# A change to a kernel

A Trainium2 kernel in raw Bass. Each change is traced through the code before it is run; then its result is given, and at the end why.

## The inputs

From the reference program:

~~~python
kernel_name = 'mk_cond_resid_d2_seqx_r8_b74d69'
_drawn_inputs = setup_inputs
def setup_inputs(seed: int=0):
    np.random.seed(seed)
    _w = jnp.asarray
    def _rec_inputs():
        import jax
        import jax.numpy as jnp
        _rk = jax.random.key(seed)
        x = -7.109e-05 + 0.9999 * jax.random.normal(jax.random.fold_in(_rk, 1), (64, 32, 512), jnp.float32)
        _lenS = 32 - jax.random.randint(jax.random.fold_in(_rk, 7), (64,), 0, max(1, 32 // 4) + 1, jnp.int32)
        _lenS2 = 32 - jax.random.randint(jax.random.fold_in(_rk, 8), (64,), 0, max(1, 32 // 4) + 1, jnp.int32)
        itok_B_0_15 = jax.random.randint(jax.random.fold_in(_rk, 11), (64,), 0, 16, jnp.int32)
        itok_B_0_23 = jax.random.randint(jax.random.fold_in(_rk, 12), (64,), 0, 24, jnp.int32)
        return (x, itok_B_0_15, itok_B_0_23)
    x, itok_B_0_15, itok_B_0_23 = _rec_inputs()
    def _L0_cond_setup():
        import jax, jax.numpy as jnp
        import numpy as np
        MAX_LORAS = 16
        IN, OUT = (512, 512)
        B, S = (8, 256)
        key = jax.random.key(seed)
        k1, k2, k3 = jax.random.split(key, 3)
        x = jax.random.normal(k1, (B, S, IN), dtype=jnp.float32)
        adapter_ids = jax.random.randint(k2, (B,), 0, MAX_LORAS)
        weight = jax.random.normal(k3, (MAX_LORAS, OUT, IN), dtype=jnp.float32) * 0.02
        return {'x': x, 'adapter_ids': adapter_ids, 'weight': weight}
    _L0_cond_all = _L0_cond_setup()
    _L0_cond_in = {k: v for k, v in _L0_cond_all.items() if k in ('weight',)}
    del _L0_cond_all
    def _L1_cond_setup():
        import jax, jax.numpy as jnp
        import numpy as np
        R = 16
        ALPHA = 32
        SCALING = ALPHA / R
        SLOTS = 32
        IN_F = 512
        OUT_F = 512
        B, T = (8, 128)
        key = jax.random.key(seed)
        k1, k2, k3, k4, k5, k6 = jax.random.split(key, 6)
        x = jax.random.normal(k1, (B, T, IN_F), dtype=jnp.float32)
        adapter_mapping = jax.random.randint(k2, (B,), 0, SLOTS, dtype=jnp.int32)
        W = jax.random.normal(k3, (OUT_F, IN_F), dtype=jnp.float32) * 0.02
        b = jax.random.normal(k4, (OUT_F,), dtype=jnp.float32) * 0.02
        lora_As = jax.random.normal(k5, (SLOTS, IN_F, R), dtype=jnp.float32) * 0.02
        lora_Bs = jax.random.normal(k6, (SLOTS, R, OUT_F), dtype=jnp.float32) * 0.02
        return {'x': x, 'adapter_mapping': adapter_mapping, 'W': W, 'b': b, 'lora_As': lora_As, 'lora_Bs': lora_Bs}
    _L1_cond_all = _L1_cond_setup()
    _L1_cond_in = {k: v for k, v in _L1_cond_all.items() if k in ('W', 'b', 'lora_As', 'lora_Bs')}
    del _L1_cond_all
    return {'x': x, 'itok_B_0_15': itok_B_0_15, 'itok_B_0_23': itok_B_0_23, 'L0_cond_weight': _L0_cond_in['weight'], 'L1_cond_W': _L1_cond_in['W'], 'L1_cond_b': _L1_cond_in['b'], 'L1_cond_lora_As': _L1_cond_in['lora_As'], 'L1_cond_lora_Bs': _L1_cond_in['lora_Bs']}
def setup_inputs(seed=0):
    import zlib
    import numpy as np
    out = dict(_drawn_inputs(seed))
    spreads = {}
    factors = {'L1_cond_b': 3.658}
    for name, (base, spread) in spreads.items():
        noise = np.random.default_rng([zlib.crc32(name.encode()), seed]).standard_normal(out[name].shape)
        drawn = base * np.exp(spread * noise) if base else spread * noise
        out[name] = jnp.asarray(drawn.astype(out[name].dtype))
    for name, factor in factors.items():
        out[name] = (out[name] * factor).astype(out[name].dtype)
    return out
~~~

## The kernel

This version passes the check below. Parts that the changes do not touch are left out, as marked.

~~~python
import concourse.bass as bass
from concourse import mybir
from contextlib import ExitStack
B, T, D = 64, 32, 512
NA, SLOTS, R = 16, 32, 16
SCALING = 2.0
P = 128
C = D // P
G = P // T
TILES = B // G
PAIRS = TILES // 2
HALF = P // 2
IDS, ID, SLOT, LT, IOTA, K4, BROW, ONE = 0, 64, 65, 66, 130, 258, 274, 306
NPLAN = ONE + B
P32, P16, ODD, EVEN, MASK, IDENT = 0, 1, 2, 3, 4, 260
NCONST = IDENT + P
CAPS = (8, 7, 6, 6, 5, 5, 5, 4, 4, 4, 4, 4, 4, 4, 4, 4)
GAP = max(CAPS)
DUMP = B + GAP
COLS = DUMP + GAP
WIDE = GAP * T
LAG = 2
def widest(v):
    return CAPS[v]
T_ROW, T_LORA, T_ADAPTER_OF, T_ADAPTER, T_TO, T_FROM, T_COUNT, T_REDO = 0, 64, 128, 192, 208, 224, 240, 256
NTABLE = 257
PLAN_DIAG, PLAN_PLACE, PLAN_ALL = 11, 16, 19
NW, NB, NO = 7, 4, 3
STAGE = 3
W1_ITEM = 2
PIECES = ((0, 2), (2, 2), (4, 2), (6, 2), (8, 2), (10, 2), (12, 2), (14, 1), (15, 1))
TURN_BANKS = 5
RAW_BY_DVE = (9, 11, 13, 15)
RANKS_AT_ONCE = 4
RANK_BY_DVE = tuple(r for r in range(B // 2) if r // RANKS_AT_ONCE % 2 == 1)
def item(v):
    return v if v < W1_ITEM else v + 1
def window_of(i):
    return i if i < W1_ITEM else i - 1
def ranks_for(v):
    return min(B, sum(CAPS[:v + 1]))
def up_to(n, chosen):
    return sum(k < n for k in chosen)
def piece_of(i):
    return max(k for k, (first, n) in enumerate(PIECES) if first <= i)
def two_adapter_layers(nc, x, meta, weights, w1, bias, lora_a, lora_b, consts, out):
    f32, f32r, i32 = mybir.dt.float32, mybir.dt.float32r, mybir.dt.int32
    ALU, ACT, AX = mybir.AluOpType, mybir.ActivationFunctionType, mybir.AxisListType
    ctx = ExitStack()
    with ctx:
        def sb(name, shape, dt=f32):
            return ctx.enter_context(nc.sbuf_tensor(name, shape, dt))
        def sem(name):
            return ctx.enter_context(nc.semaphore(name))
        cst = sb("cst", [P, NCONST])
        warm = sb("warm", [P, 2 * P])
        ident = cst[:, IDENT:IDENT + P]
# ... lines 58 to 74 left out
        w_raw = sb("w_raw", [P, NW, C, D])
        w1_hi = sb("w1_hi", [P, C, D], f32r)
        w1_lo = sb("w1_lo", [P, C, D], f32r)
        xx = sb("xx", [P, C, COLS * T])
        x_all = sb("x_all", [P, C, B * T])
        redo_x = x_all[:, :, 0:P + C * R]
        own = sb("own", [P, 2, C, 2, 2 * P], f32r)
        a_raw = sb("a_raw", [P, 2, D])
        a_parts = sb("a_parts", [P, C, 2, 2, HALF], f32r)
        b_raw = sb("b_raw", [P, NB, D])
        b_hi = sb("b_hi", [P, 2, D], f32r)
        b_lo = sb("b_lo", [P, 2, D], f32r)
        h_low = sb("h_low", [HALF, 2 * P])
        h_sum = sb("h_sum", [HALF, 2 * P])
        h_all = sb("h_all", [HALF, 2 * P])
        h_own = sb("h_own", [HALF, 2 * P])
        h_parts = sb("h_parts", [P, 2 * P], f32r)
        bias_sb = sb("bias_sb", [P, D])
        o_tok = sb("o_tok", [P, NO, D])
        PA = ctx.enter_context(nc.psum_tensor("PA", [P, C, D], f32))
        PB = ctx.enter_context(nc.psum_tensor("PB", [P, C, D], f32))
        Hb, S = PB[:, 2, :], PB[:, 3, :]
        h_by = Hb.rearrange("p (j s t) -> p j s t", j=2, s=2)
        a_by = S.rearrange("p (c j r) -> p c j r", c=C, j=2)
        bc_ps = PB[0:B, 2, 0:2 * B]
        table_ps = PB[0:1, 3, 0:NTABLE]
        rows_ps = PB[:, 2, 2 * B:2 * B + TILES]
        lora_ps = PB[:, 2, 2 * B + TILES:2 * B + 3 * TILES]
        s_cst, s_meta, s_bias = sem("s_cst"), sem("s_meta"), sem("s_bias")
        w_in = [sem(f"w_in{k}") for k in range(NW)]
        w_first = sem("w_first")
        x_in = [sem(f"x_in{k}") for k in range(len(PIECES))]
        a_in = [sem(f"a_in{k}") for k in range(2)]
        b_in = [sem(f"b_in{k}") for k in range(NB)]
        o_out = [sem(f"o_out{k}") for k in range(NO)]
        o_last = sem("o_last")
        s_plan, caps_ready = sem("s_plan"), sem("caps_ready")
        bc_ready, tables_ps_ready, rows_ps_ready, lora_ps_ready = [
            sem(n) for n in ("bc_ready", "tables_ps_ready", "rows_ps_ready", "lora_ps_ready")]
        table_ready, rows_ready, lora_rows_ready, redo_ready = [
            sem(n) for n in ("table_ready", "rows_ready", "lora_rows_ready", "redo_ready")]
        pads_ready, w_diag, warm_ready = sem("pads_ready"), sem("w_diag"), sem("warm_ready")
        w1_hi_ready, w1_lo_ready = sem("w1_hi_ready"), sem("w1_lo_ready")
        x_turned, raw_by_act, raw_by_dve = sem("x_turned"), sem("raw_by_act"), sem("raw_by_dve")
        ranks_by_act, ranks_by_dve = sem("ranks_by_act"), sem("ranks_by_dve")
        mm_half, x1_ready = sem("mm_half"), sem("x1_ready")
        own_hi_ready, own_lo_ready = sem("own_hi_ready"), sem("own_lo_ready")
        a_turned, a_hi_ready, a_lo_ready = sem("a_turned"), sem("a_hi_ready"), sem("a_lo_ready")
        b_hi_ready, b_lo_ready = sem("b_hi_ready"), sem("b_lo_ready")
        h_done, h_own_ready, h_hi_ready, h_lo_ready = sem("h_done"), sem("h_own_ready"), sem("h_hi_ready"), sem("h_lo_ready")
        h_low_ready, h_sum_ready, h_all_ready = sem("h_low_ready"), sem("h_sum_ready"), sem("h_all_ready")
        tile_done, o_ready = sem("tile_done"), sem("o_ready")
        redo_in, redo_turned, redo_xa, redo_x1_ps, redo_x1, redo_h_ps, redo_h, redo_y_ps, redo_o, redo_out, redo_next, redo_seen = [
            sem(n) for n in ("redo_in", "redo_turned", "redo_xa", "redo_x1_ps", "redo_x1", "redo_h_ps", "redo_h", "redo_y_ps",
                             "redo_o", "redo_out", "redo_next", "redo_seen")]
        block = ctx.enter_context(nc.Block())
        def turn_bank(i):
            k = i % TURN_BANKS
            return PA[:, k, :] if k < C else PB[:, k - C, :]
        def tile_in(i):
            return w_raw[:, STAGE + i // C, i % C, :]
        def banks(h):
            return PA[:, 2 * h:2 * h + 2, :]
        def raw_ready(eng, tiles):
            eng.wait_ge(raw_by_act, tiles - up_to(tiles, RAW_BY_DVE))
            if up_to(tiles, RAW_BY_DVE):
                eng.wait_ge(raw_by_dve, up_to(tiles, RAW_BY_DVE))
        def place_raw(eng, i):
            eng.wait_ge(x_turned, i + 1)
            to, of = x_all[:, :, P * i:P * i + P], turn_bank(i).rearrange("p (c t) -> p c t", c=C)
            return to, of
        def x_piece(k):
            i, n = PIECES[k]
            return w_raw[:, STAGE + i // C, i % C:i % C + n, :]
        def pairs(h):
            return h[:, :].rearrange("p (j t) -> p j t", j=2)
        def y_of(t):
            return PB[:, t % 2, :] if t < NA - LAG else PA[:, t - NA + LAG, :]
        def load_values(eng, names, column, n, lo, hi):
            regs = [eng.alloc_register(f"{names}{k}_{eng.engine.name}") for k in range(n)]
            eng.load(regs, table[0:1, column:column + n])
            return [eng.snap(r, min_val=lo, max_val=hi) for r in regs]
        def stored(k):
            return 16 * len(range(k, TILES - 2, NO))
        def last_rows(eng, j):
            return [load_values(eng, f"last{t}_", T_ROW + G * t + j, 2, 0, (B - 1) * T) for t in (TILES - 2, TILES - 1)]
        def store_half(eng, t, j, at):
            eng.wait_ge(o_ready, t + 1)
            for s in range(2):
                eng.dma_start(out[bass.ds(at[s], T), :], o_tok[T * (j + s):T * (j + s) + T, t % NO, :]).then_inc(o_last, 16)
        def redo_count(eng):
            eng.wait_ge(redo_ready, 1)
            return eng.value_load(table[0:1, T_REDO:T_REDO + 1], min_val=0, max_val=B)
        @block.sync
        def _(sp):
            sp.dma_start(mt[:, :], meta).then_inc(s_meta, 16)
            for k, (i, n) in enumerate(PIECES):
                sp.dma_start(x_piece(k), x[P * i:P * i + P * n, :].rearrange("(t p) d -> p t d", p=P)).then_inc(x_in[k], 16)
            def free_slot(i):
                if STAGE <= i < NW:
                    sp.wait_ge(x_turned, C * (i - STAGE) + C)
                elif i - NW == W1_ITEM:
                    sp.wait_ge(w1_lo_ready, 2)
                elif i >= NW:
                    sp.wait_ge(mm_half, 2 * window_of(i - NW) + 2)
            def adapter_in(v):
                i = item(v)
                a = sp.value_load(table[0:1, T_ADAPTER + v:T_ADAPTER + v + 1], min_val=0, max_val=NA - 1)
                if v == 0:
                    sp.dma_start(w_raw[:, 0, :, 0:2 * P], weights[bass.ds(a, 1), :, :, 0:2 * P]).then_inc(w_in[0], 16)
                    sp.dma_start(w_raw[:, 0, :, 2 * P:D], weights[bass.ds(a, 1), :, :, 2 * P:D]).then_inc(w_first, 16)
                    return
                free_slot(i)
                sp.dma_start(w_raw[:, i % NW, :, :], weights[bass.ds(a, 1), :, :, :]).then_inc(w_in[i % NW], 16)
            def lora_a_in(g):
                if g >= 2:
                    sp.wait_ge(a_turned, g - 1)
                for half in range(2):
                    at = load_values(sp, f"lora{g}_{half}_", T_LORA + 2 * G * g + G * half, G, 0, (SLOTS - 1) * R)
                    for j in range(G):
                        to = HALF * half + R * j
                        sp.dma_start(a_raw[to:to + R, g % 2, :], lora_a[bass.ds(at[j], R), :]).then_inc(a_in[g % 2], 16)
            sp.wait_ge(table_ready, 1)
            for v in range(W1_ITEM):
                adapter_in(v)
            free_slot(W1_ITEM)
            sp.dma_start(w_raw[:, W1_ITEM % NW, :, :], w1).then_inc(w_in[W1_ITEM % NW], 16)
            adapter_in(2)
            lora_a_in(0)
            adapter_in(3)
            adapter_in(4)
            sp.dma_start(bias_sb[:, :], bias).then_inc(s_bias, 16)
            redo = redo_count(sp)
            adapter_in(5)
            lora_a_in(1)
            for v in range(6, NA):
                adapter_in(v)
                if v in (7, 10, 12, 14):
                    lora_a_in({7: 2, 10: 3, 12: 4, 14: 5}[v])
            lora_a_in(PAIRS - 2)
            lora_a_in(PAIRS - 1)
            at = last_rows(sp, 0)
            store_half(sp, TILES - 2, 0, at[0])
            store_half(sp, TILES - 1, 0, at[1])
            for k in range(NO):
                sp.wait_ge(o_out[k], stored(k))
            sp.wait_ge(o_last, 2 * G * 16)
            sp.sem_inc(redo_next, 1)
            with sp.If(redo > 0), sp.Fori(0, redo) as r:
                sp.wait_ge(redo_next, r + 1)
                a = sp.value_load(table[0:1, bass.ds(r + T_ADAPTER_OF, 1)], min_val=0, max_val=NA - 1)
                row = sp.value_load(table[0:1, bass.ds(r + T_ROW, 1)], min_val=0, max_val=(B - 1) * T)
                lora = sp.value_load(table[0:1, bass.ds(r + T_LORA, 1)], min_val=0, max_val=(SLOTS - 1) * R)
                sp.dma_start(w_raw[:, 0, :, :], weights[bass.ds(a, 1), :, :, :]).then_inc(redo_in, 16)
                sp.dma_start(w_raw[:, 1, :, :], w1).then_inc(redo_in, 16)
                sp.dma_start(w_raw[0:T, 2, 0, :], x[bass.ds(row, T), :]).then_inc(redo_in, 16)
                sp.dma_start(a_raw[0:R, 0, :], lora_a[bass.ds(lora, R), :]).then_inc(redo_in, 16)
                sp.dma_start(b_raw[0:R, 0, :], lora_b[bass.ds(lora, R), :]).then_inc(redo_in, 16)
                sp.wait_ge(redo_o, r + 1)
                sp.dma_start(out[bass.ds(row, T), :], o_tok[0:T, 0, :]).then_inc(redo_out, 16)
                sp.wait_ge(redo_out, 16 * r + 16)
                sp.sem_inc(redo_next, 1)
        @block.gpsimd
        def _(pool):
            def add_identity_to_w1():
                pool.wait_ge(w_in[W1_ITEM % NW], 16)
                slot = w_raw[:, W1_ITEM % NW, :, :]
                own = bass.AP(slot.tensor, slot.offset, [list(slot.ap[0]), [D + P, C], [1, P]])
                pool.tensor_tensor(own, own, ident.unsqueeze(1).to_broadcast([P, C, P]), ALU.add).then_inc(w_diag, 1)
            def lora_b_in(t):
                if t >= NB:
                    pool.wait_ge(b_lo_ready, t - NB + 1)
                pool.indirect_dma_start(b_raw[:, t % NB, :], None, lora_b,
                                        bass.IndirectOffsetOnAxis(ap=lora_rows[:, t:t + 1], axis=0))\
                    .then_inc(b_in[t % NB], 16)
            def store(t):
                pool.wait_ge(o_ready, t + 1)
                pool.indirect_dma_start(out, bass.IndirectOffsetOnAxis(ap=rows[:, t:t + 1], axis=0),
                                        o_tok[:, t % NO, :], None).then_inc(o_out[t % NO], 16)
            pool.memset(xx[:, :, DUMP * T:COLS * T], 0.0).then_inc(pads_ready, 1)
            pool.wait_ge(s_cst, 16)
            pool.wait_ge(lora_rows_ready, 1)
            pool.wait_ge(rows_ready, 1)
            lora_b_in(0)
            lora_b_in(1)
            add_identity_to_w1()
            for v in range(NA):
                if v > LAG and v % 2 == 1:
                    store(v - LAG - 1)
                    store(v - LAG)
                if v >= LAG and v % 2 == 0:
                    lora_b_in(v - LAG + 2)
                    lora_b_in(v - LAG + 3)
        @block.scalar
        def _(act):
            act.dma_start(cst[:, :], consts).then_inc(s_cst, 16)
            def split_w1(h):
                obs = slice(2 * P * h, 2 * P * h + 2 * P)
                act.wait_ge(w_diag, 1)
                act.activation(w1_hi[:, :, obs], w_raw[:, W1_ITEM % NW, :, obs], ACT.Copy).then_inc(w1_hi_ready, 1)
            def raw_x(i):
                to, of = place_raw(act, i)
                act.activation(to, of, ACT.Copy).then_inc(raw_by_act, 1)
            def own_rank(r, row):
                at = (r + GAP) * T
                act.activation(xx[:, :, at:at + T], x_all[:, :, bass.ds(row, T)], ACT.Copy).then_inc(ranks_by_act, 1)
            def split_own(g):
                complete = min(NA, 2 * g + LAG)
                act.wait_ge(x1_ready, 2 * complete)
                if g >= 2:
                    act.wait_ge(tile_done, 2 * g - 2)
                act.activation(own[:, g % 2, :, 0, :], xx[:, :, 2 * P * g:2 * P * g + 2 * P], ACT.Copy).then_inc(own_hi_ready, 1)
            def split_a(g):
                act.wait_ge(a_turned, g + 1)
                if g >= 1:
                    act.wait_ge(h_done, g)
                act.activation(a_parts[:, :, :, 0, :], a_by, ACT.Copy).then_inc(a_hi_ready, 1)
            def split_b(t):
                act.wait_ge(b_in[t % NB], 16 * (t // NB) + 16)
                if t >= 2:
                    act.wait_ge(tile_done, t - 1)
                act.activation(b_hi[:, t % 2, :], b_raw[:, t % NB, :], ACT.Copy).then_inc(b_hi_ready, 1)
            def split_h(g):
                act.wait_ge(h_done, g + 1)
                act.activation(pairs(h_low), h_by[HALF:P, :, 0, :], ACT.Copy).then_inc(h_low_ready, 1)
                act.wait_ge(h_own_ready, g + 1)
                if g >= 1:
                    act.wait_ge(tile_done, 2 * g)
                act.activation(h_parts[0:HALF, :], h_own[:, :], ACT.Copy).then_inc(h_hi_ready, 1)
            row = {}
            def know_rows(r):
                row.update(zip(range(r, r + RANKS_AT_ONCE),
                               load_values(act, f"row{r}_", T_ROW + r, RANKS_AT_ONCE, 0, (B - 1) * T)))
            for i in range(TILES):
                if i not in RAW_BY_DVE:
                    raw_x(i)
                if i == 8:
                    act.wait_ge(table_ready, 1)
                    know_rows(0)
                    know_rows(2 * RANKS_AT_ONCE)
            raw_ready(act, TILES)
            asked = 0
            for v in range(-2, NA):
# ... lines 318 to 324 left out
                        if asked not in row:
                            know_rows(asked)
                        own_rank(asked, row[asked])
                    asked += 1
                if v == LAG - 1:
                    split_w1(1)
                if v >= LAG - 1 and v % 2 == 1:
                    split_a((v - LAG + 1) // 2)
                if v >= LAG and v % 2 == 0:
                    split_h((v - LAG) // 2)
                    split_b(v - LAG)
                    split_b(v - LAG + 1)
            split_own(PAIRS - 1)
            split_b(TILES - 2)
# ... lines 339 to 344 left out
        def _(pe):
            def keep_warm(times, n=2 * P):
                for _ in range(times):
                    pe.matmul(PB[:, 1, 0:n], warm[:, 0:P], warm[:, 0:n], start=True, stop=True)
            def turn_x(i):
                pe.wait_ge(x_in[piece_of(i)], 16)
                if i >= TURN_BANKS:
                    raw_ready(pe, i - TURN_BANKS + 1)
                for c in range(C):
                    mm = pe.transpose(turn_bank(i)[:, P * c:P * c + P], tile_in(i)[:, P * c:P * c + P], ident)
                mm.then_inc(x_turned, 1)
            pe.wait_ge(warm_ready, 1)
            keep_warm(5)
# ... lines 358 to 363 left out
            for j in range(G):
                mm = pe.matmul(rows_ps[T * j:T * j + T, :], mf[:, BROW:BROW + T], place[:, j:B:G], start=True, stop=True)
            mm.then_inc(rows_ps_ready, 1)
            pe.matmul(table_ps[:, T_ROW:T_ROW + B], mf[:, BROW:BROW + 1], place[:, :], start=True, stop=True)
            pe.matmul(table_ps[:, T_LORA:T_LORA + B], mf[:, SLOT:SLOT + 1], place[:, :], start=True, stop=True)
# ... lines 369 to 377 left out
            for j in range(G):
                for e in range(2):
                    mm = pe.matmul(lora_ps[T * j:T * j + T, TILES * e:TILES * (e + 1)], m16[:, :],
                                   place[:, 2 * (j % 2) + e:B:G], start=True, stop=True)
            mm.then_inc(lora_ps_ready, 1)
            for i in range(3, TILES):
                turn_x(i)
                if i % 2 == 1:
                    keep_warm(1, P)
            def turn_a(g):
                pe.wait_ge(a_in[g % 2], 128 * (g // 2) + 128)
                if g >= 1:
                    pe.wait_ge(a_lo_ready, g)
                for c in range(C):
                    mm = pe.transpose(S[:, P * c:P * c + P], a_raw[:, g % 2, P * c:P * c + P], ident)
                mm.then_inc(a_turned, 1)
            def window(v, at):
                slot, n, need = item(v) % NW, widest(v) * T, ranks_for(v)
                pe.wait_ge(ranks_by_act, need - up_to(need, RANK_BY_DVE))
                pe.wait_ge(ranks_by_dve, up_to(need, RANK_BY_DVE))
                for ob in range(C):
                    h = ob // 2
                    if ob == 3 and v >= LAG - 1 and v % 2 == 1:
                        turn_a((v - LAG + 1) // 2)
                    if ob % 2 == 0:
                        if (v, h) == (0, 1):
                            pe.wait_ge(w_first, 16)
                        elif h == 0:
                            pe.wait_ge(w_in[slot], 16 * (item(v) // NW) + 16)
                        if v >= 1:
                            pe.wait_ge(x1_ready, 2 * v + h - 1)
                    for c in range(C):
                        mm = pe.matmul(banks(h)[:, ob % 2, 0:n], w_raw[:, slot, c, P * ob:P * ob + P],
                                       xx[:, c, bass.ds(at, n)], start=(c == 0), stop=(c == C - 1))
                    if ob % 2 == 1:
                        mm.then_inc(mm_half, 1)
            def base(t):
                if 2 <= t < NA - LAG:
                    pe.wait_ge(o_ready, t - 1)
                k, ts = t // 2 % 2, slice(P * (t % 2), P * (t % 2) + P)
                for c in range(C):
                    pe.matmul(y_of(t), own[:, k, c, 0, ts], w1_hi[:, c, :], start=(c == 0), stop=False)
                    pe.matmul(y_of(t), own[:, k, c, 0, ts], w1_lo[:, c, :], start=False, stop=False)
                    pe.matmul(y_of(t), own[:, k, c, 1, ts], w1_hi[:, c, :], start=False, stop=False)
            def lora_h(g):
                pe.wait_ge(own_lo_ready, g + 1)
                pe.wait_ge(a_lo_ready, g + 1)
                if g >= 1:
                    pe.wait_ge(h_own_ready, g)
                for j in range(2):
                    for c in range(C):
                        mm = pe.matmul(h_by[:, j, :, :], a_parts[:, c, j, :, :], own[:, g % 2, c, :, P * j:P * j + P],
                                       start=(c == 0), stop=(c == C - 1))
                mm.then_inc(h_done, 1)
            def adapted(t):
                pe.wait_ge(h_lo_ready, t // 2 + 1)
                pe.wait_ge(b_lo_ready, t + 1)
                h = h_parts[:, P * (t % 2):P * (t % 2) + P]
                pe.matmul(y_of(t), h, b_hi[:, t % 2, :], start=False, stop=False)
                pe.matmul(y_of(t), h, b_lo[:, t % 2, :], start=False, stop=True).then_inc(tile_done, 1)
            keep_warm(2)
            pe.wait_ge(table_ready, 1)
            pe.wait_ge(lora_rows_ready, 1)
            pe.wait_ge(pads_ready, 1)
            for v in range(NA):
                if v % 4 == 0:
                    at = load_values(pe, f"from{v}_", T_FROM + v, 4, GAP * T, (GAP + B - 1) * T)
                window(v, at[v % 4])
                if v == LAG:
                    pe.wait_ge(w1_lo_ready, 2)
                if v >= LAG and v % 2 == 0:
                    lora_h((v - LAG) // 2)
                    base(v - LAG)
                if v > LAG and v % 2 == 1:
                    adapted(v - LAG - 1)
                    base(v - LAG)
                    adapted(v - LAG)
                if v == LAG:
                    redo = redo_count(pe)
# ... lines 457 to 461 left out
            with pe.If(redo > 0), pe.Fori(0, redo) as r:
                pe.wait_ge(redo_in, 80 * r + 80)
                pe.sem_inc(redo_seen, 1)
                for c in range(C):
                    pe.transpose(PA[:, 0, T * c:T * c + T], w_raw[0:T, 2, 0, P * c:P * c + P], ident[0:T, 0:T])
                for c in range(C):
                    mm = pe.transpose(PA[:, 0, P + R * c:P + R * c + R], a_raw[0:R, 0, P * c:P * c + P], ident[0:R, 0:R])
                mm.then_inc(redo_turned, 1)
                pe.wait_ge(redo_xa, r + 1)
                pe.sem_inc(redo_seen, 1)
                for ob in range(C):
                    for c in range(C):
                        mm = pe.matmul(PA[:, 1, T * ob:T * ob + T], w_raw[:, 0, c, P * ob:P * ob + P],
                                       redo_x[:, 0, T * c:T * c + T], start=(c == 0), stop=(c == C - 1))
                mm.then_inc(redo_x1_ps, 1)
                pe.wait_ge(redo_x1, r + 1)
                pe.sem_inc(redo_seen, 1)
                for c in range(C):
                    mm = pe.matmul(Hb[0:R, 0:T], redo_x[:, 0, P + R * c:P + R * c + R], redo_x[:, 1, T * c:T * c + T],
                                   start=(c == 0), stop=(c == C - 1))
                mm.then_inc(redo_h_ps, 1)
                for c in range(C):
                    pe.matmul(PB[0:T, 0, :], redo_x[:, 1, T * c:T * c + T], w_raw[:, 1, c, :], start=(c == 0), stop=False)
# ... lines 485 to 487 left out
                pe.sem_inc(redo_seen, 1)
                pe.matmul(PB[0:T, 0, :], h_own[0:R, 0:T], b_raw[0:R, 0, :], start=False, stop=True).then_inc(redo_y_ps, 1)
        @block.vector
        def _(dve):
            steps = [0]
            def step(ins):
                steps[0] += 1
                ins.then_inc(s_plan, 1)
            def settle():
                dve.wait_ge(s_plan, steps[0])
            def one(k):
                return small[:, k:k + 1]
# ... lines 500 to 549 left out
            def split_w1(h):
                obs = slice(2 * P * h, 2 * P * h + 2 * P)
                dve.wait_ge(w1_hi_ready, h + 1)
                dve.tensor_tensor(w1_lo[:, :, obs], w_raw[:, W1_ITEM % NW, :, obs], w1_hi[:, :, obs],
                                  ALU.subtract).then_inc(w1_lo_ready, 1)
            def raw_x(i):
                to, of = place_raw(dve, i)
                dve.tensor_copy(to, of).then_inc(raw_by_dve, 1)
            def own_rank(r, row):
                at = (r + GAP) * T
                dve.tensor_copy(xx[:, :, at:at + T], x_all[:, :, bass.ds(row, T)]).then_inc(ranks_by_dve, 1)
            def take_x1(v, h, to, at):
                n, obs = widest(v) * T, slice(2 * h, 2 * h + 2)
                dve.wait_ge(mm_half, 2 * v + h + 1)
                dve.tensor_tensor(xx[:, obs, bass.ds(to, n)], banks(h)[:, :, 0:n], xx[:, obs, bass.ds(at, n)], ALU.add)\
                    .then_inc(x1_ready, 1)
            def split_own(g):
                dve.wait_ge(own_hi_ready, g + 1)
                dve.tensor_tensor(own[:, g % 2, :, 1, :], xx[:, :, 2 * P * g:2 * P * g + 2 * P], own[:, g % 2, :, 0, :],
                                  ALU.subtract).then_inc(own_lo_ready, 1)
            def split_a(g):
                dve.wait_ge(a_hi_ready, g + 1)
                dve.tensor_tensor(a_parts[:, :, :, 1, :], a_by, a_parts[:, :, :, 0, :], ALU.subtract).then_inc(a_lo_ready, 1)
            def split_b(t):
                dve.wait_ge(b_hi_ready, t + 1)
                dve.tensor_tensor(b_lo[:, t % 2, :], b_raw[:, t % NB, :], b_hi[:, t % 2, :], ALU.subtract)\
                    .then_inc(b_lo_ready, 1)
            def own_h(g):
                mask = cst[0:HALF, MASK:MASK + P].unsqueeze(1).to_broadcast([HALF, 2, P])
                dve.wait_ge(h_done, g + 1)
                dve.tensor_copy(pairs(h_sum), h_by[0:HALF, :, 1, :]).then_inc(h_sum_ready, 1)
                dve.wait_ge(h_sum_ready, 2 * g + 1)
                dve.tensor_tensor(pairs(h_sum), pairs(h_sum), h_by[0:HALF, :, 0, :], ALU.add).then_inc(h_sum_ready, 1)
                dve.wait_ge(h_sum_ready, 2 * g + 2)
                dve.wait_ge(h_low_ready, g + 1)
# ... lines 585 to 589 left out
            def split_h(g):
                dve.wait_ge(h_hi_ready, g + 1)
                dve.tensor_tensor(h_parts[HALF:P, :], h_own[:, :], h_parts[0:HALF, :], ALU.subtract).then_inc(h_lo_ready, 1)
            def take_out(t):
                dve.wait_ge(tile_done, t + 1)
                if t >= NO:
                    dve.wait_ge(o_out[t % NO], 16 * (t // NO))
                dve.tensor_tensor(o_tok[:, t % NO, :], y_of(t), bias_sb[:, :], ALU.add).then_inc(o_ready, 1)
            dve.wait_ge(lora_ps_ready, 1)
            step(dve.tensor_scalar(odd_part[:, :], lora_ps[:, TILES:2 * TILES], cst[:, ODD:ODD + 1], cst[:, P16:P16 + 1],
# ... lines 600 to 609 left out
            def know_rows(r):
                row.update(zip(range(r, r + RANKS_AT_ONCE),
                               load_values(dve, f"row{r}_", T_ROW + r, RANKS_AT_ONCE, 0, (B - 1) * T)))
# ... lines 613 to 618 left out
            for v in range(-2, NA):
# ... lines 620 to 628 left out
                take_x1(v, 0, to[v % 4], at[v % 4])
                if v >= LAG and v % 2 == 0:
                    split_own((v - LAG) // 2)
                if v == LAG - 1:
                    split_w1(0)
                    split_w1(1)
                if v >= LAG - 1 and v % 2 == 1:
                    split_a((v - LAG + 1) // 2)
                take_x1(v, 1, to[v % 4], at[v % 4])
                if v == LAG:
                    dve.wait_ge(s_bias, 16)
                    redo = redo_count(dve)
                if v >= LAG and v % 2 == 0:
                    own_h((v - LAG) // 2)
                    split_h((v - LAG) // 2)
                    split_b(v - LAG)
# ... lines 645 to 656 left out
            with dve.If(redo > 0), dve.Fori(0, redo) as r:
                dve.wait_ge(redo_turned, r + 1)
                dve.tensor_copy(redo_x[:, 0, 0:P + C * R], PA[:, 0, 0:P + C * R]).then_inc(redo_xa, 1)
                dve.wait_ge(redo_x1_ps, r + 1)
                dve.tensor_tensor(redo_x[:, 1, 0:P], PA[:, 1, 0:P], redo_x[:, 0, 0:P], ALU.add).then_inc(redo_x1, 1)
                dve.wait_ge(redo_h_ps, r + 1)
                dve.tensor_scalar(h_own[0:R, 0:T], Hb[0:R, 0:T], SCALING, None, ALU.mult).then_inc(redo_h, 1)
                dve.wait_ge(redo_y_ps, r + 1)
                dve.tensor_tensor(o_tok[0:T, 0, :], PB[0:T, 0, :], bias_sb[0:T, :], ALU.add).then_inc(redo_o, 1)
def integers(ids, slots):
    import numpy as np
    b = np.arange(B)
    c = np.zeros((B, NPLAN), ids.dtype)
    c[:, IDS:IDS + B], c[:, ID], c[:, SLOT] = ids[None, :], ids, slots
    c[:, LT:LT + B] = b[None, :] < b[:, None]
    c[:, IOTA:IOTA + P] = np.arange(P)[None, :]
    c[:, K4:K4 + NA] = G * np.arange(NA)
    c[:, BROW:BROW + T] = T * b[:, None]
    c[:, ONE:ONE + B] = 1
    return c
def constants():
    import numpy as np
    p = np.arange(P)
    c = np.zeros((P, NCONST), np.float32)
    c[:, P32], c[:, P16] = p % T, p % R
    c[:, ODD], c[:, EVEN] = p // R % 2, 1 - p // R % 2
    c[:, MASK:MASK + 2 * P] = SCALING * (p[:, None] // R == np.arange(2 * P)[None, :] // T)
    c[:, IDENT:IDENT + P] = np.eye(P)
    return c
def kernel(x, itok_B_0_15, itok_B_0_23, L0_cond_weight, L1_cond_W, L1_cond_b, L1_cond_lora_As, L1_cond_lora_Bs):
# ... lines 687 to 703 left out
    args = [nc.dram_tensor(k, v.shape, mybir.dt.from_np(v.dtype), kind="ExternalInput").ap() for k, v in arrays.items()]
    out = nc.dram_tensor("out", (B * T, D), mybir.dt.float32, kind="ExternalOutput").ap()
# ... lines 706 to 709 left out
~~~

## The check

Each version is built for the chip and then run in the instruction-level simulator with its race detector on. The run must end, and the outputs must be finite and agree with the reference within bounds. A version can fail by a data race, a semaphore race, a deadlock, NaN or inf, wrong values, a read of memory that it has not written, or a refusal by the build. The simulator fills memory that was never written with NaN and refuses most reads of bytes that still belong to an earlier tile.

## Change 1, to the kernel above

~~~diff
--- before.py
+++ after.py
@@ -25,18 +25,19 @@
 T_ROW, T_LORA, T_ADAPTER_OF, T_ADAPTER, T_TO, T_FROM, T_COUNT, T_REDO = 0, 64, 128, 192, 208, 224, 240, 256
 NTABLE = 257
 PLAN_DIAG, PLAN_PLACE, PLAN_ALL = 11, 16, 19
-NW, NB, NO = 7, 4, 3
-STAGE = 3
-W1_ITEM = 2
+NW, NB, NO = 5, 4, 3
+STAGE = 1
+W1_ITEM, A_ITEM = 2, 3
+A_GROUPS = SLOTS * R // P
 PIECES = ((0, 2), (2, 2), (4, 2), (6, 2), (8, 2), (10, 2), (12, 2), (14, 1), (15, 1))
 TURN_BANKS = 5
 RAW_BY_DVE = (9, 11, 13, 15)
 RANKS_AT_ONCE = 4
 RANK_BY_DVE = tuple(r for r in range(B // 2) if r // RANKS_AT_ONCE % 2 == 1)
 def item(v):
-    return v if v < W1_ITEM else v + 1
+    return v if v < W1_ITEM else v + 2
 def window_of(i):
-    return i if i < W1_ITEM else i - 1
+    return i if i < W1_ITEM else i - 2
 def ranks_for(v):
     return min(B, sum(CAPS[:v + 1]))
 def up_to(n, chosen):
@@ -79,8 +80,8 @@
         x_all = sb("x_all", [P, C, B * T])
         redo_x = x_all[:, :, 0:P + C * R]
         own = sb("own", [P, 2, C, 2, 2 * P], f32r)
-        a_raw = sb("a_raw", [P, 2, D])
-        a_parts = sb("a_parts", [P, C, 2, 2, HALF], f32r)
+        a_slots = sb("a_slots", [P, SLOTS, C, 2, R], f32r)
+        a_parts = sb("a_parts", [P, 2, C, 2, 2, HALF], f32r)
         b_raw = sb("b_raw", [P, NB, D])
         b_hi = sb("b_hi", [P, 2, D], f32r)
         b_lo = sb("b_lo", [P, 2, D], f32r)
@@ -93,9 +94,8 @@
         o_tok = sb("o_tok", [P, NO, D])
         PA = ctx.enter_context(nc.psum_tensor("PA", [P, C, D], f32))
         PB = ctx.enter_context(nc.psum_tensor("PB", [P, C, D], f32))
-        Hb, S = PB[:, 2, :], PB[:, 3, :]
+        Hb = PB[:, 2, :]
         h_by = Hb.rearrange("p (j s t) -> p j s t", j=2, s=2)
-        a_by = S.rearrange("p (c j r) -> p c j r", c=C, j=2)
         bc_ps = PB[0:B, 2, 0:2 * B]
         table_ps = PB[0:1, 3, 0:NTABLE]
         rows_ps = PB[:, 2, 2 * B:2 * B + TILES]
@@ -104,7 +104,6 @@
         w_in = [sem(f"w_in{k}") for k in range(NW)]
         w_first = sem("w_first")
         x_in = [sem(f"x_in{k}") for k in range(len(PIECES))]
-        a_in = [sem(f"a_in{k}") for k in range(2)]
         b_in = [sem(f"b_in{k}") for k in range(NB)]
         o_out = [sem(f"o_out{k}") for k in range(NO)]
         o_last = sem("o_last")
@@ -119,7 +118,7 @@
         ranks_by_act, ranks_by_dve = sem("ranks_by_act"), sem("ranks_by_dve")
         mm_half, x1_ready = sem("mm_half"), sem("x1_ready")
         own_hi_ready, own_lo_ready = sem("own_hi_ready"), sem("own_lo_ready")
-        a_turned, a_hi_ready, a_lo_ready = sem("a_turned"), sem("a_hi_ready"), sem("a_lo_ready")
+        a_turned, a_hi_ready, a_lo_ready, a_dealt = sem("a_turned"), sem("a_hi_ready"), sem("a_lo_ready"), sem("a_dealt")
         b_hi_ready, b_lo_ready = sem("b_hi_ready"), sem("b_lo_ready")
         h_done, h_own_ready, h_hi_ready, h_lo_ready = sem("h_done"), sem("h_own_ready"), sem("h_hi_ready"), sem("h_lo_ready")
         h_low_ready, h_sum_ready, h_all_ready = sem("h_low_ready"), sem("h_sum_ready"), sem("h_all_ready")
@@ -146,6 +145,9 @@
         def x_piece(k):
             i, n = PIECES[k]
             return w_raw[:, STAGE + i // C, i % C:i % C + n, :]
+        def a_group(k):
+            by_slot = PB[:, C - 1 - k, :].rearrange("p (c s r) -> p s c r", c=C, r=R)
+            return by_slot, a_slots[:, P // R * k:P // R * k + P // R, :, 0, :], a_slots[:, P // R * k:P // R * k + P // R, :, 1, :]
         def pairs(h):
             return h[:, :].rearrange("p (j t) -> p j t", j=2)
         def y_of(t):
@@ -175,6 +177,8 @@
                     sp.wait_ge(x_turned, C * (i - STAGE) + C)
                 elif i - NW == W1_ITEM:
                     sp.wait_ge(w1_lo_ready, 2)
+                elif i - NW == A_ITEM:
+                    sp.wait_ge(a_turned, A_GROUPS)
                 elif i >= NW:
                     sp.wait_ge(mm_half, 2 * window_of(i - NW) + 2)
             def adapter_in(v):
@@ -186,33 +190,18 @@
                     return
                 free_slot(i)
                 sp.dma_start(w_raw[:, i % NW, :, :], weights[bass.ds(a, 1), :, :, :]).then_inc(w_in[i % NW], 16)
-            def lora_a_in(g):
-                if g >= 2:
-                    sp.wait_ge(a_turned, g - 1)
-                for half in range(2):
-                    at = load_values(sp, f"lora{g}_{half}_", T_LORA + 2 * G * g + G * half, G, 0, (SLOTS - 1) * R)
-                    for j in range(G):
-                        to = HALF * half + R * j
-                        sp.dma_start(a_raw[to:to + R, g % 2, :], lora_a[bass.ds(at[j], R), :]).then_inc(a_in[g % 2], 16)
             sp.wait_ge(table_ready, 1)
             for v in range(W1_ITEM):
                 adapter_in(v)
             free_slot(W1_ITEM)
             sp.dma_start(w_raw[:, W1_ITEM % NW, :, :], w1).then_inc(w_in[W1_ITEM % NW], 16)
+            free_slot(A_ITEM)
+            sp.dma_start(w_raw[:, A_ITEM % NW, :, :], lora_a.rearrange("(g p) d -> p g d", p=P)).then_inc(w_in[A_ITEM % NW], 16)
             adapter_in(2)
-            lora_a_in(0)
-            adapter_in(3)
-            adapter_in(4)
             sp.dma_start(bias_sb[:, :], bias).then_inc(s_bias, 16)
             redo = redo_count(sp)
-            adapter_in(5)
-            lora_a_in(1)
-            for v in range(6, NA):
+            for v in range(3, NA):
                 adapter_in(v)
-                if v in (7, 10, 12, 14):
-                    lora_a_in({7: 2, 10: 3, 12: 4, 14: 5}[v])
-            lora_a_in(PAIRS - 2)
-            lora_a_in(PAIRS - 1)
             at = last_rows(sp, 0)
             store_half(sp, TILES - 2, 0, at[0])
             store_half(sp, TILES - 1, 0, at[1])
@@ -228,7 +217,7 @@
                 sp.dma_start(w_raw[:, 0, :, :], weights[bass.ds(a, 1), :, :, :]).then_inc(redo_in, 16)
                 sp.dma_start(w_raw[:, 1, :, :], w1).then_inc(redo_in, 16)
                 sp.dma_start(w_raw[0:T, 2, 0, :], x[bass.ds(row, T), :]).then_inc(redo_in, 16)
-                sp.dma_start(a_raw[0:R, 0, :], lora_a[bass.ds(lora, R), :]).then_inc(redo_in, 16)
+                sp.dma_start(w_raw[0:R, 3, 0, :], lora_a[bass.ds(lora, R), :]).then_inc(redo_in, 16)
                 sp.dma_start(b_raw[0:R, 0, :], lora_b[bass.ds(lora, R), :]).then_inc(redo_in, 16)
                 sp.wait_ge(redo_o, r + 1)
                 sp.dma_start(out[bass.ds(row, T), :], o_tok[0:T, 0, :]).then_inc(redo_out, 16)
@@ -247,6 +236,14 @@
                 pool.indirect_dma_start(b_raw[:, t % NB, :], None, lora_b,
                                         bass.IndirectOffsetOnAxis(ap=lora_rows[:, t:t + 1], axis=0))\
                     .then_inc(b_in[t % NB], 16)
+            def deal_a(g):
+                if g >= 2:
+                    pool.wait_ge(h_done, g - 1)
+                at = load_values(pool, f"lora{g}_", T_LORA + 2 * G * g, 2 * G, 0, (SLOTS - 1) * R)
+                for k in range(2 * G):
+                    of = a_slots[:, bass.ds(at[k] // R, 1), :, :, :]
+                    pool.tensor_copy(a_parts[:, g % 2, :, k // G, :, R * (k % G):R * (k % G) + R], of.rearrange("p s c h r -> p (s c) h r"))\
+                        .then_inc(a_dealt, 1)
             def store(t):
                 pool.wait_ge(o_ready, t + 1)
                 pool.indirect_dma_start(out, bass.IndirectOffsetOnAxis(ap=rows[:, t:t + 1], axis=0),
@@ -258,6 +255,10 @@
             lora_b_in(0)
             lora_b_in(1)
             add_identity_to_w1()
+            pool.wait_ge(table_ready, 1)
+            pool.wait_ge(a_hi_ready, A_GROUPS)
+            pool.wait_ge(a_lo_ready, A_GROUPS)
+            deal_a(0)
             for v in range(NA):
                 if v > LAG and v % 2 == 1:
                     store(v - LAG - 1)
@@ -265,6 +266,8 @@
                 if v >= LAG and v % 2 == 0:
                     lora_b_in(v - LAG + 2)
                     lora_b_in(v - LAG + 3)
+                    if v <= NA - 2:
+                        deal_a((v - LAG) // 2 + 1)
         @block.scalar
         def _(act):
             act.dma_start(cst[:, :], consts).then_inc(s_cst, 16)
@@ -284,11 +287,10 @@
                 if g >= 2:
                     act.wait_ge(tile_done, 2 * g - 2)
                 act.activation(own[:, g % 2, :, 0, :], xx[:, :, 2 * P * g:2 * P * g + 2 * P], ACT.Copy).then_inc(own_hi_ready, 1)
-            def split_a(g):
-                act.wait_ge(a_turned, g + 1)
-                if g >= 1:
-                    act.wait_ge(h_done, g)
-                act.activation(a_parts[:, :, :, 0, :], a_by, ACT.Copy).then_inc(a_hi_ready, 1)
+            def split_a(k):
+                of, hi, lo = a_group(k)
+                act.wait_ge(a_turned, k + 1)
+                act.activation(hi, of, ACT.Copy).then_inc(a_hi_ready, 1)
             def split_b(t):
                 act.wait_ge(b_in[t % NB], 16 * (t // NB) + 16)
                 if t >= 2:
@@ -328,8 +330,9 @@
                     asked += 1
                 if v == LAG - 1:
                     split_w1(1)
-                if v >= LAG - 1 and v % 2 == 1:
-                    split_a((v - LAG + 1) // 2)
+                if v == LAG - 1:
+                    for k in range(A_GROUPS):
+                        split_a(k)
                 if v >= LAG and v % 2 == 0:
                     split_h((v - LAG) // 2)
                     split_b(v - LAG)
@@ -384,12 +387,10 @@
                 turn_x(i)
                 if i % 2 == 1:
                     keep_warm(1, P)
-            def turn_a(g):
-                pe.wait_ge(a_in[g % 2], 128 * (g // 2) + 128)
-                if g >= 1:
-                    pe.wait_ge(a_lo_ready, g)
+            def turn_a(k):
+                pe.wait_ge(w_in[A_ITEM % NW], 16)
                 for c in range(C):
-                    mm = pe.transpose(S[:, P * c:P * c + P], a_raw[:, g % 2, P * c:P * c + P], ident)
+                    mm = pe.transpose(PB[:, C - 1 - k, P * c:P * c + P], w_raw[:, A_ITEM % NW, k, P * c:P * c + P], ident)
                 mm.then_inc(a_turned, 1)
             def window(v, at):
                 slot, n, need = item(v) % NW, widest(v) * T, ranks_for(v)
@@ -397,8 +398,9 @@
                 pe.wait_ge(ranks_by_dve, up_to(need, RANK_BY_DVE))
                 for ob in range(C):
                     h = ob // 2
-                    if ob == 3 and v >= LAG - 1 and v % 2 == 1:
-                        turn_a((v - LAG + 1) // 2)
+                    if v == LAG - 1 and ob >= 2:
+                        turn_a(2 * ob - 4)
+                        turn_a(2 * ob - 3)
                     if ob % 2 == 0:
                         if (v, h) == (0, 1):
                             pe.wait_ge(w_first, 16)
@@ -412,6 +414,10 @@
                     if ob % 2 == 1:
                         mm.then_inc(mm_half, 1)
             def base(t):
+                if t == 0:
+                    pe.wait_ge(a_lo_ready, A_GROUPS)
+                if t % 2 == 0:
+                    pe.wait_ge(own_lo_ready, t // 2 + 1)
                 if 2 <= t < NA - LAG:
                     pe.wait_ge(o_ready, t - 1)
                 k, ts = t // 2 % 2, slice(P * (t % 2), P * (t % 2) + P)
@@ -421,12 +427,12 @@
                     pe.matmul(y_of(t), own[:, k, c, 1, ts], w1_hi[:, c, :], start=False, stop=False)
             def lora_h(g):
                 pe.wait_ge(own_lo_ready, g + 1)
-                pe.wait_ge(a_lo_ready, g + 1)
+                pe.wait_ge(a_dealt, 2 * G * (g + 1))
                 if g >= 1:
                     pe.wait_ge(h_own_ready, g)
                 for j in range(2):
                     for c in range(C):
-                        mm = pe.matmul(h_by[:, j, :, :], a_parts[:, c, j, :, :], own[:, g % 2, c, :, P * j:P * j + P],
+                        mm = pe.matmul(h_by[:, j, :, :], a_parts[:, g % 2, c, j, :, :], own[:, g % 2, c, :, P * j:P * j + P],
                                        start=(c == 0), stop=(c == C - 1))
                 mm.then_inc(h_done, 1)
             def adapted(t):
@@ -446,8 +452,8 @@
                 if v == LAG:
                     pe.wait_ge(w1_lo_ready, 2)
                 if v >= LAG and v % 2 == 0:
+                    base(v - LAG)
                     lora_h((v - LAG) // 2)
-                    base(v - LAG)
                 if v > LAG and v % 2 == 1:
                     adapted(v - LAG - 1)
                     base(v - LAG)
@@ -465,7 +471,7 @@
                 for c in range(C):
                     pe.transpose(PA[:, 0, T * c:T * c + T], w_raw[0:T, 2, 0, P * c:P * c + P], ident[0:T, 0:T])
                 for c in range(C):
-                    mm = pe.transpose(PA[:, 0, P + R * c:P + R * c + R], a_raw[0:R, 0, P * c:P * c + P], ident[0:R, 0:R])
+                    mm = pe.transpose(PA[:, 0, P + R * c:P + R * c + R], w_raw[0:R, 3, 0, P * c:P * c + P], ident[0:R, 0:R])
                 mm.then_inc(redo_turned, 1)
                 pe.wait_ge(redo_xa, r + 1)
                 pe.sem_inc(redo_seen, 1)
@@ -567,9 +573,10 @@
                 dve.wait_ge(own_hi_ready, g + 1)
                 dve.tensor_tensor(own[:, g % 2, :, 1, :], xx[:, :, 2 * P * g:2 * P * g + 2 * P], own[:, g % 2, :, 0, :],
                                   ALU.subtract).then_inc(own_lo_ready, 1)
-            def split_a(g):
-                dve.wait_ge(a_hi_ready, g + 1)
-                dve.tensor_tensor(a_parts[:, :, :, 1, :], a_by, a_parts[:, :, :, 0, :], ALU.subtract).then_inc(a_lo_ready, 1)
+            def split_a(k):
+                of, hi, lo = a_group(k)
+                dve.wait_ge(a_hi_ready, k + 1)
+                dve.tensor_tensor(lo, of, hi, ALU.subtract).then_inc(a_lo_ready, 1)
             def split_b(t):
                 dve.wait_ge(b_hi_ready, t + 1)
                 dve.tensor_tensor(b_lo[:, t % 2, :], b_raw[:, t % NB, :], b_hi[:, t % 2, :], ALU.subtract)\
@@ -632,9 +639,10 @@
                 if v == LAG - 1:
                     split_w1(0)
                     split_w1(1)
-                if v >= LAG - 1 and v % 2 == 1:
-                    split_a((v - LAG + 1) // 2)
                 take_x1(v, 1, to[v % 4], at[v % 4])
+                if v == LAG - 1:
+                    for k in range(A_GROUPS):
+                        split_a(k)
                 if v == LAG:
                     dve.wait_ge(s_bias, 16)
                     redo = redo_count(dve)
~~~

### Trace

1. The diff, in order.
- `NW` 7→5, `STAGE` 3→1, new `A_ITEM = 3` and `A_GROUPS = 4`; `item`/`window_of` shift by 2.
- `a_raw` goes; `a_slots` [P,32,4,2,16] arrives; `a_parts` gains a dim of 2.
- `S`, `a_by` and `a_in` go; `a_dealt` and `a_group` arrive.
- SP: `free_slot` case for `A_ITEM`, one DMA of all of `lora_a` into slot 3, `lora_a_in` removed, redo LoRA block in `w_raw[0:R, 3, 0, :]`.
- Pool: `deal_a`.
- ACT/DVE: `split_a(k)` four times at v=1.
- PE: `turn_a(k)` into PB banks 3,2,1,0 in window 1; new waits in `base`; `lora_h` waits `a_dealt` and follows `base`.

2. Space per partition. `w_raw` loses 2·4·512·4 = 16384 B, `a_raw` loses 4096 B. `a_slots` adds 32·4·2·16·4 = 16384 B, `a_parts` adds 4096 B. The net is 0, so the fit is unchanged.

3. Slots. x tiles stage in slots 1 to 4 (`STAGE + i // C`, i=15 gives 4). Item 1 waits x_turned 4, w1 (2) waits 8, A (3) waits 12, adapter 2 (item 4) waits 16. Slot 0 holds no x. Item 5 (v=3) waits mm_half 2 and item 6 waits 4. Item 7 waits `w1_lo_ready` 2, item 8 waits `a_turned` 4, item 9 waits 2·window_of(4)+2 = 6, and item 17 waits 2·10+2 = 22. Each wait covers the last reader of its slot. Slot 2's other readers, Pool's diagonal add and ACT's hi split, precede `w1_lo_ready`.

4. `w_in` counts. Slot 3: A brings 16, and item 8 brings 32 only after `a_turned` 4, so `turn_a`'s wait for 16 has one cause. Window 6 waits 16·(8//5)+16 = 32. Window 0 uses `w_in[0]` 16 plus `w_first`; item 5 makes 32 after window 0. Window 5, item 7, waits 32 on slot 2. Consistent.

5. Does SP now stall at `redo_count` with only adapters 0 to 2 issued? The `redo_ready` increment is not printed. DVE itself waits for it at v=2 after `take_x1(2, 1)`, and PE waits at the end of v=2. Windows 0 to 2 use items 0, 1 and 4, all issued before SP's wait. If DVE's plan makes the increment, it must come by that point, with no need for adapter 3. No printed cycle.

6. PSUM at window 1. ob=2 runs turn_a(0), turn_a(1) into banks 3, 2; ob=3 runs turn_a(2), turn_a(3) into banks 1, 0. Are older readers finished? Bank 3 held `table_ps`, which DVE reads before its loop; window 1 has already waited x1_ready 1, signalled by `take_x1(0, 0)`, later in DVE's strict FIFO. Bank 2 held `bc_ps`, `rows_ps` and `lora_ps`; no printed PE line waits `rows_ready`. DVE reads `lora_ps` before its loop, and window 1 has already waited x1_ready 1, signalled by `take_x1(0, 0)`, later in DVE's strict FIFO. If ACT were the `rows_ps` reader, `ranks_by_act` would cover it likewise. Bank 0 was turn bank 4; ACT passes `raw_ready(act, TILES)` before the ranks, and PE waits those. Bank 1 held PE's own warm-up.

7. Readers of the turned groups. ACT waits a_turned k+1 and DVE waits a_hi_ready k+1, so ACT on bank 3-(k+1) and DVE on bank 3-k are in different banks. PE's next write to these banks is base(0) into bank 0, which waits `a_lo_ready` 4; that count implies all four hi reads. base(1) and lora_h(0) follow on PE. The transposes sit between complete ob groups in PA, so no accumulation is cut.

8. Cycles at v=1. PE: turn_a(0..1), wait x1_ready 2, ob 2, turn_a(2..3), ob 3, mm_half 4. DVE: take_x1(1,0), both w1 splits, take_x1(1,1), then split_a. ACT: split_w1(1), then split_a. x1_ready 2 comes from v=0. w_diag needs Pool's add, which precedes Pool's wait for a_lo_ready. No engine waits backwards.

9. Layout. The rearranged DMA gives w_raw[p,3,g,:] = row 128g+p. Transposed, bank column 128c+16s+r is slot 8k+s, rank r; `a_group` views it as [P,8,4,16], equal to both destinations. Three free dims fit the three 3-D patterns of the Trainium skill's scalar-operands page for tensor_tensor. The DVE split has one PSUM input, which the PSUM page allows.

10. `deal_a`: at[k] is slot·16, and //R gives 0..31. The source merges to [P,4,2,16] (slot step 128 = 4·32), the destination `a_parts[:, g%2, :, k//G, :, 16(k%4)...]` is [P,4,2,16]. Old rows were HALF·half+R·j with table index 8g+4·half+j, so k maps identically. Each copy stays within its partitions and uses SBUF only, legal for GpSimd. Source bytes are complete after a_hi_ready 4 and a_lo_ready 4. Loading eight registers and the `//` expression are new forms, with no printed line against them.

11. `a_parts` reuse. g=0 and 1 are fresh. g=2 (v=4) waits h_done 1, lora_h(0). g=7 (v=14) waits h_done 6, lora_h(5), the last reader of buffer 1. lora_h(g) waits 8(g+1): 8, 16, … 64, all increments from one in-order engine. Pool reaches deal_a(g) at v=2g after store(2g-3), whose o_ready needs adapted(2g-3) at PE's v=2g-1; lora_h(g) is at v=2g+2. At v=4, `lora_b_in(4)` needs b_lo_ready 1, from v=2. No cycle.

12. The swap. `base` reads `own` before lora_h's wait; the new `own_lo_ready` t//2+1 supplies it, and odd t follows on PE. Could base(2) at v=4 wait o_ready 1 while DVE sits in own_h(1), which needs lora_h(1) after it? The printed part of DVE's loop does not show where `take_out(0)` is called, and own_h is partly left out. PE runs adapted(0) and adapted(1) at v=3, so an odd-window `take_out` ends before own_h(1). The printed lines show no such cycle. `own` reuse still rests on tile_done 2g-2, later than both base and lora_h of that pair.

13. Redo. The five loads still make 80 per trip. Slot 3's last reader is window 11, before the final stores that SP waits for, and PE transposes from that same place after redo_in. The removed `a_raw` has no printed user left.

14. Weighing. No fault follows from the printed lines. The riskiest new access is turn_a(1) and turn_a(3) overwriting banks 2 and 0; it is closed by `pe.wait_ge(x1_ready, 2 * v + h - 1)` and the rank waits before it, and base(0) by `pe.wait_ge(a_lo_ready, A_GROUPS)`. What remains is the hidden `take_out` placement and the builder's view of the new Pool load and copy. The forecast is a pass.

Verdict before the run: it passes the check (chance of passing: 80 in 100).

### Result

The version passed the check. It also gave the right result on a Trainium2 chip.

## Why change 1 passed

A near version failed with a data race:

~~~text
RaceCondition: Single-core race (core 0)
READ(own) without proper synchronization with prior op WRITE(own) which is Activation instruction #35, but this READ is only synchronized with Activation instructions through #30.
Prior Instruction I-1349 : ACT Activation wait:S[x1_ready]>=4 out=[dt.float32r@own_set:[[4096, 128], [512, 4], [1, 256]]] in=[dt.float32@xx_set:[[10240, 128], [2560, 4], [1, 256]], 0, 1, 0] func=ActivationFunctionType.Copy  update:S[own_hi_ready]++1
[cut]
~~~

From that version to this one:

~~~diff
--- before.py
+++ after.py
@@ -267,5 +267,5 @@
                     lora_b_in(v - LAG + 2)
                     lora_b_in(v - LAG + 3)
-                    if v < NA - 2:
+                    if v <= NA - 2:
                         deal_a((v - LAG) // 2 + 1)
         @block.scalar
@@ -415,4 +415,8 @@
                         mm.then_inc(mm_half, 1)
             def base(t):
+                if t == 0:
+                    pe.wait_ge(a_lo_ready, A_GROUPS)
+                if t % 2 == 0:
+                    pe.wait_ge(own_lo_ready, t // 2 + 1)
                 if 2 <= t < NA - LAG:
                     pe.wait_ge(o_ready, t - 1)
~~~

The easiest place to break is the swap on PE: `base(v - LAG)` now runs before `lora_h((v - LAG) // 2)`. In the kernel before the change, `lora_h` came first, and its `pe.wait_ge(own_lo_ready, g + 1)` also protected the matmuls in `base` that read `own`. The passing version puts `pe.wait_ge(own_lo_ready, t // 2 + 1)` into `base` for even t. Odd t follows on the same engine. DVE's `split_own` waits `own_hi_ready` before it increments `own_lo_ready`, so the one wait covers both halves of `own`.

The near version lacks that wait. Its message names ACT's write of `own` with `wait:S[x1_ready]>=4`. That is `split_own(0)`: complete = min(16, 2) = 2, and 2·2 = 4. The reader's instruction is cut from the message, but the code leaves only `base`: DVE's `split_own` waits `own_hi_ready` and `lora_h` waits `own_lo_ready`, and `base(0)` is the first call that reads this half of `own`.

The near version also lacks `pe.wait_ge(a_lo_ready, A_GROUPS)`. `base(0)` writes PB bank 0, where `turn_a(3)` left group 3 for ACT and DVE. That count of 4 orders their reads first. No run shows that hazard by itself (not run).

The third line that differs is a separate fault that the message does not report. With `if v < NA - 2` the last call on Pool is `deal_a(6)`, at v=12, so `a_dealt` ends at 7·8 = 56. The wait in `lora_h(7)` for 64, whose call is in left-out lines, could not be met (not run by itself).

The deciding rule comes from the code and the message: a consumer on another engine must wait on an increment that follows the write's completion. The simulator pass and the separate chip run agree.

The trace in hindsight. The forecast was right. Step 12 decided it: it saw that `base` had lost the wait in `lora_h` and named the `own_lo_ready` wait that replaces it. Step 7 closed PB bank 0. Step 14 ranked the bank overwrites as riskiest, while the near run failed on `own`.

Step 11 is false in "lora_h(g) is at v=2g+2" for g=7: v would be 16 and the loop ends at 15, so that call is in left-out lines. It is also false in "after store(2g-3)" for g=1, which gives store(-1); Pool's first store is at v=3. "Pool reaches deal_a(g) at v=2g" is false for g=0, as `deal_a(0)` stands before Pool's loop.

Steps 5, 6 and 12 rested partly on left-out lines (`redo_ready`, the `rows_ps` reader, `take_out`), and step 10 on the builder taking the new Pool load. The result settles these for the tested inputs.

To carry over. When two calls on one engine swap order, list the waits inside the call that used to run first, and check that the other call now has a wait, its own or an earlier one on that engine, for every buffer it reads and every buffer or PSUM bank it overwrites.
